# A change to a kernel

A Trainium2 kernel in Tile for eight cores. Each change is traced through the code before it is run; then its result is given, and at the end why.

## The inputs

From the reference program:

~~~python
kernel_name = 'mk_cond_resid_d4_seqx_r2_3bbf1d'
~~~

The reference program's inputs, by name, type and shape, before any split over the cores:

~~~text
x: bfloat16 [128, 128, 2048]
cond_128: bfloat16 [128, 128]
fside_S_0: bfloat16 [128]
L0_cond_weight: bfloat16 [128, 32, 9]
L0_cond_c_weight: bfloat16 [128, 128]
L1_cond_W0: bfloat16 [128, 128]
L1_cond_b0: bfloat16 [128]
L1_cond_W1: bfloat16 [128, 128]
L1_cond_b1: bfloat16 [128]
L1_cond_W2: bfloat16 [128, 8]
L1_cond_b2: bfloat16 [8]
L1_cond_weight: bfloat16 [8, 128, 128, 1]
L1_cond_bias_k: bfloat16 [8, 128]
L2_cond_weight: bfloat16 [128, 32, 9]
L2_cond_c_weight: bfloat16 [128, 128]
L3_cond_W0: bfloat16 [128, 128]
L3_cond_b0: bfloat16 [128]
L3_cond_W1: bfloat16 [128, 128]
L3_cond_b1: bfloat16 [128]
L3_cond_W2: bfloat16 [128, 8]
L3_cond_b2: bfloat16 [8]
L3_cond_weight: bfloat16 [8, 128, 128, 1]
L3_cond_bias_k: bfloat16 [8, 128]
~~~

## The kernel

This version passes the check below.

~~~python
from contextlib import ExitStack
import ml_dtypes
import numpy as np
import concourse.bass as bass
import concourse.tile as tile
from concourse import mybir
from concourse.kernels.custom_comms.operand import get_peer_info
from concourse.libnrt import PhysicalAddress, logical_to_physical_core_id
BF = mybir.dt.bfloat16
F32 = mybir.dt.float32
ACT = mybir.ActivationFunctionType
ALU = mybir.AluOpType
AX = mybir.AxisListType
ENG = mybir.EngineType
R = 8
W = R - 1
ARRIVAL = (0, 1, 3, 4, 2, 5, 6)
C = 128
L = 2048
T = 9
H = 4
SEG = 512
ALL_STEPS = 2
WORKER_STEPS = 16
STEPS = ALL_STEPS + WORKER_STEPS
NRX = 4
NX = 3
def input_shard_spec():
    return {}
def _constants():
    ident = np.eye(128, dtype=np.float32)
    p = np.arange(128)
    rep = (p[:, None] % 32 == p[None, :] % 32).astype(np.float32)
    return np.concatenate([ident, rep], axis=1).astype(ml_dtypes.bfloat16)
def _core(rank_logical):
    return PhysicalAddress.from_phys(logical_to_physical_core_id(rank_logical))
def kernel(tc, ins, outs):
    with ExitStack() as es:
        es.enter_context(tc.manual_schedule(engines={ENG.PE, ENG.Activation, ENG.DVE, ENG.SP, ENG.Pool}))
        _kernel(tc, es, ins, outs)
def _kernel(tc, es, ins, outs):
    nc = tc.nc
    out = outs[0]
    x = ins["x"]
    groups = [list(range(R))]
    pid = nc.sync.partition_id()
    wid = (pid + (W - 1)) % W
    const = es.enter_context(tc.sbuf_pool(name="const", bufs=1))
    work = es.enter_context(tc.sbuf_pool(name="work", bufs=2))
    zpool = es.enter_context(tc.sbuf_pool(name="z", bufs=3))
    psum = es.enter_context(tc.psum_pool(name="psum", bufs=1))
    rx = [const.tile([128, W, L], BF, name=f"rx{i}") for i in range(NRX)]
    xt = [const.tile([128, L + 2 * H], BF, name=f"x{i}") for i in range(NX)]
    x2t = [const.tile([128, L + 2 * H], BF, name=f"xm{i}") for i in range(2)]
    turn = 0
    def pair(which, k):
        return psum.tile([128, 2, 512], F32, name=f"ps{which}{k}")
    def banks():
        nonlocal turn
        ps = [pair(turn, k) for k in range(2)]
        turn ^= 1
        return [ps[k // 2][:, k % 2] for k in range(4)], ps
    def load(eng, name, shape, src):
        t = const.tile(shape, BF, name=name)
        eng.dma_start(out=t[:], in_=src)
        return t
    def sample_index(s):
        if s < ALL_STEPS:
            return pid + R * s
        return wid + (R * ALL_STEPS + W * (s - ALL_STEPS))
    def load_x(s):
        def go():
            nc.sync.dma_start(
                out=xt[s % NX][:, H:H + L],
                in_=x[bass.ds(sample_index(s), 1)].rearrange("b p l -> p (b l)"),
            )
        if s < ALL_STEPS:
            go()
        else:
            with tc.If(pid != 0):
                go()
    def row(v):
        return v.rearrange("(a n) -> a n", a=1)
    layer = ("L1", "L3")
    convs = ("L0", "L2")
    wl, cw, wk, mlp = [None] * 2, [None] * 2, [None] * 2, {}
    def load_wl(eng, j):
        wl[j] = load(eng, f"wl{j}", [32, 4, 32 * T], ins[f"{convs[j]}_cond_weight"].rearrange("(g o) i t -> o g (i t)", g=4))
    def load_cw(eng, j):
        cw[j] = load(eng, f"cw{j}", [128, 128], ins[f"{convs[j]}_cond_c_weight"][:, :])
    def load_wk(eng, j):
        wk[j] = load(eng, f"wk{j}", [128, 8, 128], ins[f"{layer[j]}_cond_weight"].rearrange("k o i a -> o k (i a)"))
    def load_w(eng, nm, j):
        v = ins[f"{layer[j]}_cond_{nm}"]
        mlp[nm, j] = load(eng, f"{nm}_{j}", list(v.shape), v[:, :])
    def load_b(eng, nm, j):
        v = ins[f"{layer[j]}_cond_{nm}"]
        mlp[nm, j] = load(eng, f"{nm}_{j}", [1, v.shape[0]], row(v))
    for nm in ("b0", "b1", "b2"):
        for j in range(2):
            load_b(nc.gpsimd, nm, j)
    load_w(nc.gpsimd, "W2", 0)
    fs = load(nc.gpsimd, "fs", [1, 128], row(ins["fside_S_0"]))
    for j in range(2):
        load_w(nc.gpsimd, "bias_k", j)
    cst = load(nc.scalar, "cst", [128, 256], nc.inline_tensor(_constants(), name="own_consts")[:, :])
    ident = cst[:, 0:128]
    rep = cst[:, 128:256]
    load_wl(nc.scalar, 0)
    load_w(nc.scalar, "W0", 0)
    load_w(nc.scalar, "W1", 0)
    cond = const.tile([STEPS, C], BF, name="cond")
    cond_in = ins["cond_128"]
    nc.sync.dma_start(
        out=cond[0:ALL_STEPS],
        in_=cond_in[0:R * ALL_STEPS].rearrange("(s r) d -> s r d", r=R)[:, bass.ds(pid, 1)].rearrange("s r d -> s (r d)"),
    )
    nc.sync.dma_start(
        out=cond[ALL_STEPS:STEPS],
        in_=cond_in[R * ALL_STEPS:].rearrange("(s r) d -> s r d", r=W)[:, bass.ds(wid, 1)].rearrange("s r d -> s (r d)"),
    )
    load_w(nc.sync, "W0", 1)
    load_w(nc.sync, "W1", 1)
    load_w(nc.sync, "W2", 1)
    load_x(0)
    load_cw(nc.sync, 0)
    load_wk(nc.sync, 0)
    load_wl(nc.sync, 1)
    load_cw(nc.sync, 1)
    load_x(1)
    load_wk(nc.sync, 1)
    tiny = const.tile([1, STEPS], BF, name="tiny")
    warm = const.tile([128, 512], BF, name="warm")
    ones = const.tile([1, STEPS], BF, name="ones")
    nc.vector.memset(ones[:], 1.0)
    nc.vector.memset(warm[:], 0.0)
    nc.scalar.activation(tiny[:], ones[:], ACT.Gelu)
    for t in (*xt, *x2t):
        nc.vector.memset(t[:, 0:H], 0.0)
        nc.vector.memset(t[:, H + L:], 0.0)
    nc.vector.memset(xt[2][:, H:H + L], 0.0)
    load_x(2)
    diag = const.tile([128, 4, 128], BF, name="diag")
    nc.vector.memset(diag[:], 0.0)
    for g in range(4):
        nc.vector.tensor_copy(diag[:, g, 32 * g:32 * g + 32], ident[:, 32 * g:32 * g + 32])
    wc = [const.tile([128, T, 32], BF, name=f"wc{j}") for j in range(2)]
    cwr = [const.tile([128, 4, 4, 32], BF, name=f"cwr{j}") for j in range(2)]
    cbias = [const.tile([128, 4, STEPS], F32, name=f"cb{j}") for j in range(2)]
    wt = [const.tile([128, 2, 512], BF, name=f"wt{j}") for j in range(2)]
    cT = const.tile([128, STEPS], BF, name="cT")
    arep = const.tile([STEPS, 16, 32], BF, name="arep")
    abc = const.tile([128, 4, STEPS], F32, name="abc")
    aT = const.tile([8, 2, STEPS], BF, name="aT")
    mbias = const.tile([128, 2, STEPS], F32, name="mbias")
    mm = nc.tensor.matmul
    def conv_weights(j, ps):
        v = wl[j][:].rearrange("o g (i t) -> o g i t", t=T)
        for t in range(T):
            o = ps[:, 32 * t:32 * t + 32]
            mm(o, v[:, :, :, t], ident[0:32, 0:32], start=True, stop=t != H)
            if t == H:
                mm(o, rep[0:32, :], ident[0:32, 0:32], start=False, stop=True)
        nc.vector.tensor_copy(wc[j][:].rearrange("p t o -> p (t o)"), ps[:, 0:32 * T])
    def ctx_weights(j, ps):
        mm(ps, cw[j][:], ident, start=True, stop=True)
        dup = ps.rearrange("p (g o) -> p g o", g=4).unsqueeze(2).to_broadcast([128, 4, 4, 32])
        if j:
            nc.scalar.copy(cwr[j][:], dup)
        else:
            nc.vector.tensor_copy(cwr[j][:], dup)
    def conv_bias(j, ps):
        for g in range(4):
            o = ps[:, STEPS * g:STEPS * (g + 1)]
            mm(o, cwr[j][:, g].rearrange("p c o -> p (c o)"), cT[:], start=True, stop=False)
            mm(o, fsr[:, g].rearrange("p c o -> p (c o)"), ones[:], start=False, stop=True)
        nc.vector.tensor_copy(cbias[j][:].rearrange("p g s -> p (g s)"), ps[:, 0:4 * STEPS])
    def mix_weights(j, ps):
        for h in range(2):
            for q in range(4):
                mm(ps[32 * q:32 * q + 32, h], rep[:, 32 * q:32 * q + 32], diag[:].rearrange("p g o -> p (g o)"),
                   start=True, stop=False, tile_position=(0, 32 * q))
            for g in range(4):
                for q in range(4):
                    mm(ps[32 * q:32 * q + 32, h, 128 * g:128 * g + 128], wk[j][:, 4 * h + q, 32 * g:32 * g + 32], ident,
                       start=False, stop=g == 3, tile_position=(0, 32 * q))
    def mix_weights_out(j, ps):
        nc.vector.tensor_copy(wt[j][:, 0], ps[:, 0])
        nc.scalar.copy(wt[j][:, 1], ps[:, 1])
    acc, y, m, x2 = {}, {}, {}, {}
    def taps(s, j, lo=0, hi=T):
        if lo == 0:
            acc[s, j] = banks()[0]
        src = x2[s] if j else xt[s % NX]
        ps = acc[s, j]
        for t in range(lo, hi):
            for g in range(4):
                for c in range(4):
                    mm(
                        ps[g][32 * c:32 * c + 32],
                        wc[j][32 * g:32 * g + 32, t],
                        src[32 * g:32 * g + 32, SEG * c + t:SEG * c + t + SEG],
                        start=t == 0, stop=t == T - 1, tile_position=(32 * g, 32 * c),
                    )
    def conv_out(s, j, gs=range(4)):
        ps = acc[s, j]
        if gs[0] == 0:
            y[s, j] = work.tile([128, 4, SEG], BF, name=f"y{j}")
        for g in gs:
            b = cbias[j][:, g, s:s + 1]
            if g % 2:
                nc.scalar.activation(y[s, j][:, g], ps[g], ACT.Identity, bias=b)
            else:
                nc.vector.tensor_scalar_add(y[s, j][:, g], ps[g], b)
    def select(s, j):
        sel = work.tile([128, 2, 128], BF, name=f"sel{j}")
        for h in range(2):
            nc.vector.tensor_scalar(sel[:, h], rep, abc[:, 2 * j + h, s:s + 1], None, ALU.mult)
        return sel
    def aggregate(s, j, ps, sel=None):
        sel = sel or select(s, j)
        for h in range(2):
            mm(ps, sel[:, h], wt[j][:, h], start=h == 0, stop=h == 1)
        m[s, j] = mt = work.tile([128, 4, 128], BF, name=f"m{j}")
        mt = mt[:].rearrange("p g o -> p (g o)")
        if s:
            nc.scalar.copy(mt, ps)
        else:
            nc.scalar.copy(mt[:, 0:256], ps[:, 0:256])
            nc.vector.tensor_copy(mt[:, 256:512], ps[:, 256:512])
    def conv(s, j, extra=None):
        taps(s, j, 0, 6)
        if extra:
            extra()
        aggregate(s, j, pair(turn, 0)[:, 0])
        taps(s, j, 6, T)
        conv_out(s, j)
        if j == 0 and s + NX < STEPS:
            load_x(s + NX)
    def mix(s, j):
        if j:
            z = zpool.tile([128, L], BF, name="z")
            dst = z
        else:
            x2[s] = x2t[s % 2]
            dst = x2[s][:, H:H + L]
        yy, mt = y.pop((s, j)), m.pop((s, j))
        ps, wide = banks()
        for g in range(4):
            for c in range(4):
                mm(
                    ps[c], mt[32 * c:32 * c + 32, g], yy[32 * c:32 * c + 32, g],
                    start=g == 0, stop=g == 3, tile_position=(32 * c, 0),
                )
        b = mbias[:, j, s:s + 1]
        nc.scalar.activation(dst[:, 0:1024], wide[0][:].rearrange("p a b -> p (a b)"), ACT.Identity, bias=b)
        nc.vector.tensor_scalar_add(dst[:, 1024:2048], wide[1][:].rearrange("p a b -> p (a b)"), b)
        if j:
            emit(s, z)
    cc = es.enter_context(tc.collective(replica_groups=groups, shared_outs=[b[:] for b in rx], sems=(W + 1) * NRX))
    def emit(s, z):
        b = rx[s % NRX]
        slots = cc.sems[(W + 1) * (s % NRX):(W + 1) * (s % NRX + 1)]
        for arm in tc.SwitchCoreId([ENG.Pool], n=128):
            r = arm.logical % R
            if r == 0:
                if s == 0:
                    cc.wait_entry_barrier(synchronizes=[])
                if 0 < s <= STEPS - NRX:
                    old = (s - 1) % NRX
                    for k in range(W):
                        p = get_peer_info(arm.pa, _core(arm.logical + 1 + k))
                        cc.remote_sem_update(cc.sems[(W + 1) * old + W], pid=p.peer_pid, routing_id=p.peer_routing_id,
                                             dma_engine_mask=p.peer_dma_mask, release=[rx[old][:, k]])
                for k in range(W):
                    n = get_peer_info(_core(arm.logical + 1 + k), arm.pa).peer_dma_mask.bit_count()
                    cc.wait_inc(slots[k], n, acquire=[b[:, k]])
            else:
                if s >= NRX:
                    n = get_peer_info(_core(arm.logical - r), arm.pa).peer_dma_mask.bit_count()
                    cc.wait_inc(slots[W], n, block_collective=True)
                p = get_peer_info(arm.pa, _core(arm.logical - r))
                cc.remote_dma(b[:, r - 1], z[:], remote_sem=slots[r - 1], pid=p.peer_pid,
                              routing_id=p.peer_routing_id, dma_engine_mask=p.peer_dma_mask)
        with tc.If(pid == 0):
            if s < ALL_STEPS:
                base = R * s
                nc.sync.dma_start(out=out[base], in_=z[:])
                base += 1
            else:
                base = R * ALL_STEPS + W * (s - ALL_STEPS)
            for k in ARRIVAL:
                nc.sync.dma_start(out=out[base + k], in_=b[:, k])
    p0, p1 = pair(1, 0), pair(1, 1)
    at = 32 * T
    def area(n):
        nonlocal at
        at += n
        return p0[:, 0, at - n:at]
    def busy(n):
        for k in range(n):
            mm(p1[:, 0], warm[:, 0:128], warm[:], start=True, stop=True)
    busy(6)
    conv_weights(0, p0[:, 0])
    busy(3)
    ps = area(STEPS)
    mm(ps, cond[:], ident[0:STEPS, 0:STEPS], start=True, stop=True)
    nc.vector.tensor_copy(cT[:], ps)
    def hidden(nm, bn, h):
        ps = area(2 * STEPS)
        new = const.tile([128, 2, STEPS], BF, name=f"h{nm}")
        for j in range(2):
            o = ps[:, STEPS * j:STEPS * (j + 1)]
            mm(o, mlp[nm, j][:], h[j], start=True, stop=False)
            mm(o, mlp[bn, j][:], ones[:], start=False, stop=True)
        nc.scalar.activation(new[:].rearrange("p j s -> p (j s)"), ps, ACT.Gelu)
        return [new[:, j] for j in range(2)]
    busy(2)
    h = hidden("W0", "b0", [cT[:], cT[:]])
    busy(2)
    h = hidden("W1", "b1", h)
    nc.scalar.activation(tiny[:], ones[:], ACT.Exp)
    busy(2)
    ps = area(16)[0:STEPS]
    for j in range(2):
        o = ps[:, 8 * j:8 * j + 8]
        mm(o, h[j], mlp["W2", j][:], start=True, stop=False)
        mm(o, ones[:], mlp["b2", j][:], start=False, stop=True)
    busy(3)
    nmax = const.tile([STEPS, 2], F32, name="nmax")
    sums = const.tile([STEPS, 2], F32, name="sums")
    rs = const.tile([STEPS, 2], F32, name="rs")
    att = const.tile([STEPS, 2, 8], F32, name="att")
    nc.vector.tensor_reduce(nmax[:], ps.rearrange("s (j k) -> s j k", j=2), AX.X, ALU.max, negate=True)
    for j in range(2):
        nc.scalar.activation(att[:, j], ps[:, 8 * j:8 * j + 8], ACT.Exp, bias=nmax[:, j:j + 1], accum_out=sums[:, j:j + 1])
    def normalize(j):
        nc.vector.reciprocal(rs[:, j:j + 1], sums[:, j:j + 1])
        nc.vector.tensor_scalar(arep[:, 8 * j:8 * j + 8], att[:, j].unsqueeze(2).to_broadcast([STEPS, 8, 32]), rs[:, j:j + 1], None, ALU.mult)
    spread = area(4 * STEPS)
    def broadcast(j):
        lo, hi = 2 * STEPS * j, 2 * STEPS * (j + 1)
        for q in range(2 * j, 2 * j + 2):
            mm(spread[:, STEPS * q:STEPS * (q + 1)], arep[:, 4 * q:4 * q + 4].rearrange("s k i -> s (k i)"), ident[0:STEPS, 0:STEPS], start=True, stop=True)
        nc.vector.tensor_copy(abc[:].rearrange("p q s -> p (q s)")[:, lo:hi], spread[:, lo:hi])
    fsr = const.tile([1, 4, 4, 32], BF, name="fsr")
    taps(0, 0, 0, 3)
    ctx_weights(0, p0[:, 1, 0:128])
    normalize(0)
    nc.vector.tensor_copy(fsr[:], fs[:].rearrange("a (g o) -> a g o", g=4).unsqueeze(2).to_broadcast([1, 4, 4, 32]))
    taps(0, 0, 3, 6)
    broadcast(0)
    conv_bias(0, p0[:, 1, 128:256])
    sel = select(0, 0)
    taps(0, 0, 6, T)
    mix_weights(0, p1)
    conv_out(0, 0, (0, 1))
    mix_weights_out(0, p1)
    conv_out(0, 0, (2, 3))
    load_x(3)
    aggregate(0, 0, p1[:, 0], sel)
    conv_weights(1, p0[:, 0])
    ctx_weights(1, p0[:, 1, 256:384])
    normalize(1)
    broadcast(1)
    ps = p0[:, 0, 466:502]
    for j in range(2):
        mm(ps[0:8, STEPS * j:STEPS * (j + 1)], arep[:, 8 * j:8 * j + 8, 0], ident[0:STEPS, 0:STEPS], start=True, stop=True)
    nc.vector.tensor_copy(aT[:].rearrange("k j s -> k (j s)"), ps[0:8])
    ps = p0[:, 0, 288:324]
    conv_bias(1, p0[:, 1, 384:512])
    for j in range(2):
        mm(ps[:, STEPS * j:STEPS * (j + 1)], mlp["bias_k", j][:], aT[:, j], start=True, stop=True)
    nc.vector.tensor_copy(mbias[:].rearrange("p j s -> p (j s)"), ps)
    mix(0, 0)
    conv(1, 0)
    def later():
        ps = pair(turn, 1)
        mix_weights(1, ps)
        mix_weights_out(1, ps)
    conv(0, 1, later)
    mix(1, 0)
    mix(0, 1)
    conv(1, 1)
    conv(2, 0)
    mix(1, 1)
    mix(2, 0)
    conv(3, 0)
    conv(2, 1)
    mix(3, 0)
    mix(2, 1)
    conv(4, 0)
    conv(3, 1)
    mix(4, 0)
    for s in range(5, STEPS):
        conv(s, 0)
        mix(s - 2, 1)
        conv(s - 1, 1)
        mix(s, 0)
    mix(STEPS - 2, 1)
    conv(STEPS - 1, 1)
    mix(STEPS - 1, 1)
~~~

## The check

Each version is built for the chip and then run in the instruction-level simulator with its race detector on. The run must end, and the outputs must be finite and agree with the reference within bounds. A version can fail by a data race, a semaphore race, a deadlock, NaN or inf, wrong values, a read of memory that it has not written, or a refusal by the build. The simulator fills memory that was never written with NaN and refuses most reads of bytes that still belong to an earlier tile. Tile gives a tile its slot at its first write; tiles of one tag take their slots in the order in which the code first writes them, while other ready work may be reordered; a deadlock over slots is found when the kernel is built.

## Change 1, to the kernel above

~~~diff
--- before.py
+++ after.py
@@ -53,13 +53,12 @@
     xt = [const.tile([128, L + 2 * H], BF, name=f"x{i}") for i in range(NX)]
     x2t = [const.tile([128, L + 2 * H], BF, name=f"xm{i}") for i in range(2)]
     turn = 0
-    def pair(which, k):
-        return psum.tile([128, 2, 512], F32, name=f"ps{which}{k}")
+    def bank(which, k):
+        return psum.tile([128, 512], F32, name=f"ps{which}{k}")
     def banks():
         nonlocal turn
-        ps = [pair(turn, k) for k in range(2)]
         turn ^= 1
-        return [ps[k // 2][:, k % 2] for k in range(4)], ps
+        return [bank(turn ^ 1, k) for k in range(4)]
     def load(eng, name, shape, src):
         t = const.tile(shape, BF, name=name)
         eng.dma_start(out=t[:], in_=src)
@@ -161,43 +160,40 @@
             mm(o, v[:, :, :, t], ident[0:32, 0:32], start=True, stop=t != H)
             if t == H:
                 mm(o, rep[0:32, :], ident[0:32, 0:32], start=False, stop=True)
-        nc.vector.tensor_copy(wc[j][:].rearrange("p t o -> p (t o)"), ps[:, 0:32 * T])
+        (nc.vector, nc.gpsimd)[j].tensor_copy(wc[j][:].rearrange("p t o -> p (t o)"), ps)
     def ctx_weights(j, ps):
         mm(ps, cw[j][:], ident, start=True, stop=True)
         dup = ps.rearrange("p (g o) -> p g o", g=4).unsqueeze(2).to_broadcast([128, 4, 4, 32])
-        if j:
-            nc.scalar.copy(cwr[j][:], dup)
-        else:
-            nc.vector.tensor_copy(cwr[j][:], dup)
+        (nc.vector, nc.gpsimd)[j].tensor_copy(cwr[j][:], dup)
     def conv_bias(j, ps):
         for g in range(4):
             o = ps[:, STEPS * g:STEPS * (g + 1)]
             mm(o, cwr[j][:, g].rearrange("p c o -> p (c o)"), cT[:], start=True, stop=False)
             mm(o, fsr[:, g].rearrange("p c o -> p (c o)"), ones[:], start=False, stop=True)
-        nc.vector.tensor_copy(cbias[j][:].rearrange("p g s -> p (g s)"), ps[:, 0:4 * STEPS])
+        nc.vector.tensor_copy(cbias[j][:].rearrange("p g s -> p (g s)"), ps)
     def mix_weights(j, ps):
         for h in range(2):
             for q in range(4):
-                mm(ps[32 * q:32 * q + 32, h], rep[:, 32 * q:32 * q + 32], diag[:].rearrange("p g o -> p (g o)"),
+                mm(ps[h][32 * q:32 * q + 32, :], rep[:, 32 * q:32 * q + 32], diag[:].rearrange("p g o -> p (g o)"),
                    start=True, stop=False, tile_position=(0, 32 * q))
             for g in range(4):
                 for q in range(4):
-                    mm(ps[32 * q:32 * q + 32, h, 128 * g:128 * g + 128], wk[j][:, 4 * h + q, 32 * g:32 * g + 32], ident,
+                    mm(ps[h][32 * q:32 * q + 32, 128 * g:128 * g + 128], wk[j][:, 4 * h + q, 32 * g:32 * g + 32], ident,
                        start=False, stop=g == 3, tile_position=(0, 32 * q))
     def mix_weights_out(j, ps):
-        nc.vector.tensor_copy(wt[j][:, 0], ps[:, 0])
-        nc.scalar.copy(wt[j][:, 1], ps[:, 1])
+        nc.vector.tensor_copy(wt[j][:, 0], ps[0][:])
+        nc.scalar.copy(wt[j][:, 1], ps[1][:])
     acc, y, m, x2 = {}, {}, {}, {}
     def taps(s, j, lo=0, hi=T):
         if lo == 0:
-            acc[s, j] = banks()[0]
+            acc[s, j] = banks()
         src = x2[s] if j else xt[s % NX]
         ps = acc[s, j]
         for t in range(lo, hi):
             for g in range(4):
                 for c in range(4):
                     mm(
-                        ps[g][32 * c:32 * c + 32],
+                        ps[g][32 * c:32 * c + 32, :],
                         wc[j][32 * g:32 * g + 32, t],
                         src[32 * g:32 * g + 32, SEG * c + t:SEG * c + t + SEG],
                         start=t == 0, stop=t == T - 1, tile_position=(32 * g, 32 * c),
@@ -209,9 +205,9 @@
         for g in gs:
             b = cbias[j][:, g, s:s + 1]
             if g % 2:
-                nc.scalar.activation(y[s, j][:, g], ps[g], ACT.Identity, bias=b)
+                nc.scalar.activation(y[s, j][:, g], ps[g][:], ACT.Identity, bias=b)
             else:
-                nc.vector.tensor_scalar_add(y[s, j][:, g], ps[g], b)
+                nc.vector.tensor_scalar_add(y[s, j][:, g], ps[g][:], b)
     def select(s, j):
         sel = work.tile([128, 2, 128], BF, name=f"sel{j}")
         for h in range(2):
@@ -222,17 +218,12 @@
         for h in range(2):
             mm(ps, sel[:, h], wt[j][:, h], start=h == 0, stop=h == 1)
         m[s, j] = mt = work.tile([128, 4, 128], BF, name=f"m{j}")
-        mt = mt[:].rearrange("p g o -> p (g o)")
-        if s:
-            nc.scalar.copy(mt, ps)
-        else:
-            nc.scalar.copy(mt[:, 0:256], ps[:, 0:256])
-            nc.vector.tensor_copy(mt[:, 256:512], ps[:, 256:512])
+        nc.scalar.copy(mt[:].rearrange("p g o -> p (g o)"), ps)
     def conv(s, j, extra=None):
         taps(s, j, 0, 6)
         if extra:
             extra()
-        aggregate(s, j, pair(turn, 0)[:, 0])
+        aggregate(s, j, bank(turn, 0)[:])
         taps(s, j, 6, T)
         conv_out(s, j)
         if j == 0 and s + NX < STEPS:
@@ -245,16 +236,20 @@
             x2[s] = x2t[s % 2]
             dst = x2[s][:, H:H + L]
         yy, mt = y.pop((s, j)), m.pop((s, j))
-        ps, wide = banks()
+        ps = banks()
         for g in range(4):
             for c in range(4):
                 mm(
-                    ps[c], mt[32 * c:32 * c + 32, g], yy[32 * c:32 * c + 32, g],
+                    ps[c][:], mt[32 * c:32 * c + 32, g], yy[32 * c:32 * c + 32, g],
                     start=g == 0, stop=g == 3, tile_position=(32 * c, 0),
                 )
         b = mbias[:, j, s:s + 1]
-        nc.scalar.activation(dst[:, 0:1024], wide[0][:].rearrange("p a b -> p (a b)"), ACT.Identity, bias=b)
-        nc.vector.tensor_scalar_add(dst[:, 1024:2048], wide[1][:].rearrange("p a b -> p (a b)"), b)
+        for c in range(4):
+            o = dst[:, SEG * c:SEG * c + SEG]
+            if c % 2:
+                nc.scalar.activation(o, ps[c][:], ACT.Identity, bias=b)
+            else:
+                nc.vector.tensor_scalar_add(o, ps[c][:], b)
         if j:
             emit(s, z)
     cc = es.enter_context(tc.collective(replica_groups=groups, shared_outs=[b[:] for b in rx], sems=(W + 1) * NRX))
@@ -291,18 +286,18 @@
                 base = R * ALL_STEPS + W * (s - ALL_STEPS)
             for k in ARRIVAL:
                 nc.sync.dma_start(out=out[base + k], in_=b[:, k])
-    p0, p1 = pair(1, 0), pair(1, 1)
+    p0, p1, *p23 = [bank(1, k) for k in range(4)]
     at = 32 * T
     def area(n):
         nonlocal at
         at += n
-        return p0[:, 0, at - n:at]
+        return p0[:, at - n:at]
     def busy(n):
         for k in range(n):
-            mm(p1[:, 0], warm[:, 0:128], warm[:], start=True, stop=True)
+            mm(p23[0][:], warm[:, 0:128], warm[:], start=True, stop=True)
     busy(6)
-    conv_weights(0, p0[:, 0])
-    busy(3)
+    conv_weights(0, p0[:, 0:32 * T])
+    busy(2)
     ps = area(STEPS)
     mm(ps, cond[:], ident[0:STEPS, 0:STEPS], start=True, stop=True)
     nc.vector.tensor_copy(cT[:], ps)
@@ -315,67 +310,60 @@
             mm(o, mlp[bn, j][:], ones[:], start=False, stop=True)
         nc.scalar.activation(new[:].rearrange("p j s -> p (j s)"), ps, ACT.Gelu)
         return [new[:, j] for j in range(2)]
-    busy(2)
+    busy(1)
     h = hidden("W0", "b0", [cT[:], cT[:]])
-    busy(2)
+    busy(1)
     h = hidden("W1", "b1", h)
     nc.scalar.activation(tiny[:], ones[:], ACT.Exp)
-    busy(2)
-    ps = area(16)[0:STEPS]
-    for j in range(2):
-        o = ps[:, 8 * j:8 * j + 8]
+    busy(1)
+    logits = area(16)[0:STEPS]
+    for j in range(2):
+        o = logits[:, 8 * j:8 * j + 8]
         mm(o, h[j], mlp["W2", j][:], start=True, stop=False)
         mm(o, ones[:], mlp["b2", j][:], start=False, stop=True)
-    busy(3)
     nmax = const.tile([STEPS, 2], F32, name="nmax")
     sums = const.tile([STEPS, 2], F32, name="sums")
     rs = const.tile([STEPS, 2], F32, name="rs")
     att = const.tile([STEPS, 2, 8], F32, name="att")
-    nc.vector.tensor_reduce(nmax[:], ps.rearrange("s (j k) -> s j k", j=2), AX.X, ALU.max, negate=True)
-    for j in range(2):
-        nc.scalar.activation(att[:, j], ps[:, 8 * j:8 * j + 8], ACT.Exp, bias=nmax[:, j:j + 1], accum_out=sums[:, j:j + 1])
-    def normalize(j):
-        nc.vector.reciprocal(rs[:, j:j + 1], sums[:, j:j + 1])
+    nc.vector.tensor_reduce(nmax[:], logits.rearrange("s (j k) -> s j k", j=2), AX.X, ALU.max, negate=True)
+    ctx_weights(0, p1[:, 0:128])
+    busy(1)
+    for j in range(2):
+        nc.scalar.activation(att[:, j], logits[:, 8 * j:8 * j + 8], ACT.Exp, bias=nmax[:, j:j + 1], accum_out=sums[:, j:j + 1])
+    fsr = const.tile([1, 4, 4, 32], BF, name="fsr")
+    nc.gpsimd.tensor_copy(fsr[:], fs[:].rearrange("a (g o) -> a g o", g=4).unsqueeze(2).to_broadcast([1, 4, 4, 32]))
+    taps(0, 0, 0, 3)
+    nc.vector.reciprocal(rs[:], sums[:])
+    for j in range(2):
         nc.vector.tensor_scalar(arep[:, 8 * j:8 * j + 8], att[:, j].unsqueeze(2).to_broadcast([STEPS, 8, 32]), rs[:, j:j + 1], None, ALU.mult)
+    conv_bias(0, p1[:, 128:128 + 4 * STEPS])
     spread = area(4 * STEPS)
-    def broadcast(j):
-        lo, hi = 2 * STEPS * j, 2 * STEPS * (j + 1)
-        for q in range(2 * j, 2 * j + 2):
-            mm(spread[:, STEPS * q:STEPS * (q + 1)], arep[:, 4 * q:4 * q + 4].rearrange("s k i -> s (k i)"), ident[0:STEPS, 0:STEPS], start=True, stop=True)
-        nc.vector.tensor_copy(abc[:].rearrange("p q s -> p (q s)")[:, lo:hi], spread[:, lo:hi])
-    fsr = const.tile([1, 4, 4, 32], BF, name="fsr")
-    taps(0, 0, 0, 3)
-    ctx_weights(0, p0[:, 1, 0:128])
-    normalize(0)
-    nc.vector.tensor_copy(fsr[:], fs[:].rearrange("a (g o) -> a g o", g=4).unsqueeze(2).to_broadcast([1, 4, 4, 32]))
-    taps(0, 0, 3, 6)
-    broadcast(0)
-    conv_bias(0, p0[:, 1, 128:256])
+    for q in range(4):
+        mm(spread[:, STEPS * q:STEPS * (q + 1)], arep[:, 4 * q:4 * q + 4].rearrange("s k i -> s (k i)"), ident[0:STEPS, 0:STEPS], start=True, stop=True)
+    taps(0, 0, 3, 5)
+    nc.vector.tensor_copy(abc[:].rearrange("p q s -> p (q s)"), spread)
+    ps = area(2 * STEPS)
+    for j in range(2):
+        mm(ps[0:8, STEPS * j:STEPS * (j + 1)], arep[:, 8 * j:8 * j + 8, 0], ident[0:STEPS, 0:STEPS], start=True, stop=True)
+    nc.vector.tensor_copy(aT[:].rearrange("k j s -> k (j s)"), ps[0:8])
     sel = select(0, 0)
-    taps(0, 0, 6, T)
-    mix_weights(0, p1)
+    taps(0, 0, 5, T)
+    ps = p0[:, 128:128 + 2 * STEPS]
+    for j in range(2):
+        mm(ps[:, STEPS * j:STEPS * (j + 1)], mlp["bias_k", j][:], aT[:, j], start=True, stop=True)
+    nc.vector.tensor_copy(mbias[:].rearrange("p j s -> p (j s)"), ps)
+    mix_weights(0, p23)
     conv_out(0, 0, (0, 1))
-    mix_weights_out(0, p1)
+    mix_weights_out(0, p23)
     conv_out(0, 0, (2, 3))
     load_x(3)
-    aggregate(0, 0, p1[:, 0], sel)
-    conv_weights(1, p0[:, 0])
-    ctx_weights(1, p0[:, 1, 256:384])
-    normalize(1)
-    broadcast(1)
-    ps = p0[:, 0, 466:502]
-    for j in range(2):
-        mm(ps[0:8, STEPS * j:STEPS * (j + 1)], arep[:, 8 * j:8 * j + 8, 0], ident[0:STEPS, 0:STEPS], start=True, stop=True)
-    nc.vector.tensor_copy(aT[:].rearrange("k j s -> k (j s)"), ps[0:8])
-    ps = p0[:, 0, 288:324]
-    conv_bias(1, p0[:, 1, 384:512])
-    for j in range(2):
-        mm(ps[:, STEPS * j:STEPS * (j + 1)], mlp["bias_k", j][:], aT[:, j], start=True, stop=True)
-    nc.vector.tensor_copy(mbias[:].rearrange("p j s -> p (j s)"), ps)
+    conv_weights(1, p1[:, 200:200 + 32 * T])
+    ctx_weights(1, p0[:, 0:128])
+    aggregate(0, 0, p23[1][:], sel)
     mix(0, 0)
-    conv(1, 0)
+    conv(1, 0, lambda: conv_bias(1, bank(turn, 1)[:, 0:4 * STEPS]))
     def later():
-        ps = pair(turn, 1)
+        ps = [bank(turn, k) for k in (1, 2)]
         mix_weights(1, ps)
         mix_weights_out(1, ps)
     conv(0, 1, later)
~~~

### Trace

1. The hunks, in order.
   - `pair` becomes `bank`: one [128, 512] F32 tile per tag `ps{which}{k}`, k 0 to 3. `banks` flips `turn` before it allocates.
   - `conv_weights` and `ctx_weights` pick `(nc.vector, nc.gpsimd)[j]` for the copies into `wc[j]` and `cwr[j]`. `conv_bias` copies all of `ps`.
   - `mix_weights` and `mix_weights_out` take a list of banks.
   - `taps`, `conv_out`, `aggregate`, `conv` and `mix` index single banks. `mix` evacuates four times 512 columns.
   - Setup: `p0, p1, *p23`, fewer `busy` matmuls, `area` over `p0`, and `logits` as a name.
   - The attention chain is reordered, `fsr` goes to GpSimd, and `mbias` moves earlier.
   - `conv_bias(1, ...)` moves into `conv(1, 0)` as `extra`, and `later` uses banks 1 and 2.

2. PSUM space. The tags are `ps00` to `ps03` and `ps10` to `ps13`, eight in all with `bufs=1`. One tile is 512 × 4 = 2048 bytes per partition, exactly one bank, so the pool takes 8 × 2 KiB = 16 KiB, all of PSUM. It fits.

3. Does the flip of `turn` hand out the right set? At entry `turn` is 0; after `turn ^= 1` it is 1, and `bank(turn ^ 1, k)` gives set 0. The old code allocated with the old `turn` and then flipped. The set is the same, so this closes.

4. Slots of set 1 over the setup. `p0, p1, *p23` hold `ps10` to `ps13`. `taps(0, 0)` takes set 0 and leaves `turn` 1. `mix(0, 0)` takes set 1 again. The last uses of the old tiles are `mix_weights_out(0, p23)` for `p23[0]`, `conv_weights(1, p1[...])`, `ctx_weights(1, p0[:, 0:128])` and `aggregate(0, 0, p23[1][:], sel)`, all written before `mix(0, 0)`. No later line uses `p0`, `p1` or `p23`. No slot cycle arises.

5. Slots after that. `conv(1, 0, ...)` takes set 0, whose earlier readers are in `conv_out(0, 0, ...)`, already issued; `turn` becomes 1. The lambda takes `bank(1, 1)`, and the aggregate takes `bank(1, 0)`; `mix(0, 0)` evacuates both without help from later work. `conv(0, 1, later)` takes set 1 with `turn` 0 after it, and `later` takes `ps01` and `ps02`, read out by `conv_out(1, 0)`. `mix(1, 0)` then takes set 0 and `mix(0, 1)` set 1. For s = 5 the loop runs `conv(5, 0)`, `mix(3, 1)`, `conv(4, 1)`, `mix(5, 0)`: each step takes the set two allocations back, already evacuated. The tail follows the same alternation. No deadlock over slots appears.

6. Columns of `p0`. `at` starts at 288: cT reaches 306, the two hidden layers 342 and 378, `logits` 394, `spread` 466, aT 502. That is within 512. `mbias` reuses 128:164 after the copy into `wc[0]` from 0:288. Can its `start=True` clear an open group? Every group in `p0` issues its stop matmul before the next group's start, and the Trainium skill's PSUM page says `first_mm` clears bits and not data. This closes.

7. Columns of `p1`: `ctx_weights(0)` uses 0:128, `conv_bias(0)` uses 128:200, and `conv_weights(1)` uses 200:488. They are disjoint and within 512.

8. Who writes the moved reads? `fsr` is written by `nc.gpsimd.tensor_copy(fsr[:], fs[:]...)`, SBUF to SBUF, before `conv_bias(0)`. `rs` is now one reciprocal over both columns of `sums`, which both Exp activations fill first. `cbias[1]` is written inside `conv(1, 0)`, and its first reader is `conv_out(0, 1)`, later. `mbias` is written before `mix(0, 0)`. `sel` reads `abc` after its copy. All are written first.

9. Operands of the GpSimd copies. In `conv_weights(1, p1[:, 200:200 + 32 * T])`, j is 1, so the line `(nc.vector, nc.gpsimd)[j].tensor_copy(wc[j][:].rearrange("p t o -> p (t o)"), ps)` becomes `nc.gpsimd.tensor_copy(wc[1], ps)`. Is `ps` in SBUF? `p1` comes from `bank(1, 1)`, which is `psum.tile([128, 512], F32, ...)` out of `tc.psum_pool`. The source is PSUM. The Trainium skill's PSUM page states that GpSimd has no PSUM read port and that any GpSimd op with a PSUM operand fails the back end's verifier ("GPSIMD Instructions cannot access PSUM"). This is a Python-level, unconditional call with a named engine, not `nc.any`, so nothing reroutes it.

10. `ctx_weights(1, p0[:, 0:128])` does the same: `dup` is a broadcast view of `p0` in PSUM, read by `nc.gpsimd.tensor_copy(cwr[1][:], dup)`. That makes two illegal operands. The j = 0 calls go to VectorE with one PSUM input, which is legal.

11. The remaining places. `mix` writes columns 512c to 512c + 511 for c 0 to 3, covering 2048, with VectorE on banks 0 and 2 and ScalarE on 1 and 3. `aggregate` copies all 512 columns on ScalarE. `emit` and its semaphores are unchanged. No fault shows there.

12. Weighing. Slots, columns and first writers hold on the printed lines. The two GpSimd reads of PSUM are certain on every schedule and independent of data, and they are met at the build, before any simulated run. The forecast is a refusal by the build.

Verdict before the run: the build refuses it (chance of passing: 2 in 100).

### Result

The version was refused by the build.

~~~text
ValueError: I-499 (InstTensorCopy): ins[0], tensor 'ps11_210', is in PSUM, which the Pool engine (nc.gpsimd) cannot read or write, and the compiler refuses it. Issue this instruction on nc.vector or nc.scalar, or give it a tensor in SBUF
~~~

## Why change 1 failed

Another version passed the same check. Against the failing version:

~~~diff
--- before.py
+++ after.py
@@ -160,11 +160,15 @@
             mm(o, v[:, :, :, t], ident[0:32, 0:32], start=True, stop=t != H)
             if t == H:
                 mm(o, rep[0:32, :], ident[0:32, 0:32], start=False, stop=True)
-        (nc.vector, nc.gpsimd)[j].tensor_copy(wc[j][:].rearrange("p t o -> p (t o)"), ps)
+        nc.vector.tensor_copy(wc[j][:].rearrange("p t o -> p (t o)"), ps)
     def ctx_weights(j, ps):
         mm(ps, cw[j][:], ident, start=True, stop=True)
+        if j:
+            narrow = const.tile([128, 128], BF, name="narrow")
+            nc.scalar.copy(narrow[:], ps)
+            ps = narrow[:]
         dup = ps.rearrange("p (g o) -> p g o", g=4).unsqueeze(2).to_broadcast([128, 4, 4, 32])
-        (nc.vector, nc.gpsimd)[j].tensor_copy(cwr[j][:], dup)
+        (nc.gpsimd if j else nc.vector).tensor_copy(cwr[j][:], dup)
     def conv_bias(j, ps):
         for g in range(4):
             o = ps[:, STEPS * g:STEPS * (g + 1)]
@@ -347,19 +351,18 @@
         mm(ps[0:8, STEPS * j:STEPS * (j + 1)], arep[:, 8 * j:8 * j + 8, 0], ident[0:STEPS, 0:STEPS], start=True, stop=True)
     nc.vector.tensor_copy(aT[:].rearrange("k j s -> k (j s)"), ps[0:8])
     sel = select(0, 0)
-    taps(0, 0, 5, T)
+    mix_weights(0, p23)
+    mix_weights_out(0, p23)
     ps = p0[:, 128:128 + 2 * STEPS]
     for j in range(2):
         mm(ps[:, STEPS * j:STEPS * (j + 1)], mlp["bias_k", j][:], aT[:, j], start=True, stop=True)
     nc.vector.tensor_copy(mbias[:].rearrange("p j s -> p (j s)"), ps)
-    mix_weights(0, p23)
-    conv_out(0, 0, (0, 1))
-    mix_weights_out(0, p23)
-    conv_out(0, 0, (2, 3))
+    taps(0, 0, 5, T)
+    conv_out(0, 0)
     load_x(3)
     conv_weights(1, p1[:, 200:200 + 32 * T])
+    aggregate(0, 0, p23[1][:], sel)
     ctx_weights(1, p0[:, 0:128])
-    aggregate(0, 0, p23[1][:], sel)
     mix(0, 0)
     conv(1, 0, lambda: conv_bias(1, bank(turn, 1)[:, 0:4 * STEPS]))
     def later():
~~~

The rule is in the message, and the Trainium skill's PSUM page says the same: GpSimd has no port to PSUM, so no GpSimd instruction may take a PSUM operand.

`(nc.vector, nc.gpsimd)[j].tensor_copy(wc[j][:].rearrange("p t o -> p (t o)"), ps)` names the engine itself. The call `conv_weights(1, p1[:, 200:200 + 32 * T])` gives j = 1, so the engine is Pool, and `ps` is a slice of `p1`, which is `bank(1, 1)`: tag `ps11`, from `tc.psum_pool`. The message names `ins[0]`, tensor `ps11_210`, of an `InstTensorCopy`, which is that source.

`ctx_weights(1, p0[:, 0:128])`, written next, gives Pool the view `dup` of `p0`, also in PSUM. The build stopped at the first, so this one is not run. The j = 0 calls go to `nc.vector`, which may read PSUM.

The passing version cures both. `nc.vector.tensor_copy` now reads `ps` for `wc[j]`. For `ctx_weights` with j = 1, `nc.scalar.copy(narrow[:], ps)` first moves the data to an SBUF tile of `const`, and Pool expands `narrow[:]`. No PSUM operand is left on Pool.

The earlier passing kernel was protected by its engines: `nc.vector` for `wc`, `nc.scalar.copy` or `nc.vector` for `cwr`.

On a chip. The build refuses this version, so no program exists and nothing reaches a chip.

The trace in hindsight. Step 9 decided it: it traced `ps` back to `bank(1, 1)` and showed that the explicit `nc.gpsimd` call reads PSUM, which is the operand the message names. Step 10 found a second fault of the same kind, on `p0`; the build stopped before it, and the passing version has neither.

Recounted: `area` ends at 306, 342, 378, 394, 466 and 502; `p1` holds 0:128, 128:200 and 200:488; eight banks fill 16 KiB. Steps 4 and 5 on slots are not settled by the refusal itself. The passing version keeps the same tags and `turn` order but reorders setup lines, so its pass supports them only in part.

To carry over. When a change moves a copy to `nc.gpsimd`, especially through an index such as `(nc.vector, nc.gpsimd)[j]`, trace the source and destination of each call for each `j` back to the pool that allocated them; a PSUM pool makes the call illegal.
